# A change to a kernel

A Trainium2 kernel in Tile for eight cores. Each change is traced through the code before it is run; then its result is given, and at the end why.

## The inputs

From the reference program:

~~~python
kernel_name = 'mk_xattn_ffn_d1_seqx_r4_f18d63'
~~~

The reference program's inputs, by name, type and shape, before any split over the cores:

~~~text
x: bfloat16 [32, 112, 256]
ctx_1024: bfloat16 [32, 375, 256]
L0_xattn_ln_l_w: bfloat16 [256]
L0_xattn_ln_l_b: bfloat16 [256]
L0_xattn_ln_c_w: bfloat16 [256]
L0_xattn_ln_c_b: bfloat16 [256]
L0_xattn_Wq: bfloat16 [256, 1024]
L0_xattn_Wkv: bfloat16 [256, 2048]
L0_xattn_Wo: bfloat16 [1024, 256]
L0_xattn_bo: bfloat16 [256]
L0_ffn_w1_w: bfloat16 [1024, 256]
L0_ffn_w1_s: bfloat16 [1024]
L0_ffn_w2_w: bfloat16 [1024, 256]
L0_ffn_w2_s: bfloat16 [1024]
L0_ffn_h1_w: bfloat16 [1024, 1024]
L0_ffn_h1_s: bfloat16 [1024]
L0_ffn_h2_w: bfloat16 [1024, 1024]
L0_ffn_h2_s: bfloat16 [1024]
L0_ffn_w3_w: bfloat16 [256, 1024]
L0_ffn_w3_s: bfloat16 [256]
~~~

## The kernel

This version passes the check below.

~~~python
import concourse.bass as bass
import concourse.tile as tile
from concourse import mybir
from concourse.masks import make_identity
from concourse.kernels.custom_comms.mesh import tile_mesh_allgather_device
BF = mybir.dt.bfloat16
F32 = mybir.dt.float32
ACT = mybir.ActivationFunctionType
ALU = mybir.AluOpType
AX = mybir.AxisListType
PSUM = bass.MemoryType.PSUM
NB = 4
N = 112
S = 375
SP_ = 125
D = 256
H = 16
DH = 64
INNER = 1024
HID = 1024
EPS = 1e-5
CLIP = 11.0
GROUPS = [list(range(8))]
def input_shard_spec():
    b = (("core_a", "core_b", "hbm"), None, None)
    return {"x": b, "ctx_1024": b}
def kernel(tc, ins, outs):
    nc = tc.nc
    x, ctx = ins["x"], ins["ctx_1024"]
    Wq, Wkv, Wo = ins["L0_xattn_Wq"], ins["L0_xattn_Wkv"], ins["L0_xattn_Wo"]
    out = outs[0]
    with (
        tc.tile_pool(name="const", bufs=1) as cp,
        tc.tile_pool(name="work", bufs=2) as wp,
        tc.tile_pool(name="small", bufs=4) as sp,
        tc.tile_pool(name="ps_proj", bufs=3, space=PSUM) as pproj,
        tc.tile_pool(name="ps_s", bufs=2, space=PSUM) as pss,
        tc.tile_pool(name="ps_o", bufs=1, space=PSUM) as pso,
    ):
        ctx_sb = []
        for b in range(NB):
            ctx_t = cp.tile([SP_, 3, D], BF, name=f"ctx{b}")
            ctx_sb.append(ctx_t)
        x_sb = cp.tile([N, NB, D], BF, name="x_sb")
        wq = cp.tile([128, 2, INNER], BF, name="wq")
        wkv = cp.tile([128, 2, 2 * INNER], BF, name="wkv")
        wo = cp.tile([128, 8, D], BF, name="wo")
        vec_sb = cp.tile([40, 128], BF, name="vec_sb")
        bo_bc = cp.tile([N, D], BF, name="bo_bc")
        s3_bc = cp.tile([N, D], BF, name="s3_bc")
        nc.sync.dma_start(out=ctx_sb[0][:], in_=ctx[0].rearrange("(p j) d -> p j d", j=3))
        nc.sync.dma_start(out=x_sb[:], in_=x[:, :, :].rearrange("b n d -> n b d"))
        wkv_v = Wkv[:, :].rearrange("(k p) o -> p k o", p=128)
        nc.scalar.dma_start(out=wkv[:, :, 0:INNER], in_=wkv_v[:, :, 0:INNER])
        nc.scalar.dma_start(out=wq[:], in_=Wq[:, :].rearrange("(k p) o -> p k o", p=128))
        nc.scalar.dma_start(out=wkv[:, :, INNER:], in_=wkv_v[:, :, INNER:])
        row = 0
        vec_rows = {}
        for nm in ["L0_xattn_ln_c_w", "L0_xattn_ln_c_b", "L0_xattn_ln_l_w", "L0_xattn_ln_l_b",
                   "L0_ffn_w1_s", "L0_ffn_w2_s", "L0_ffn_h1_s", "L0_ffn_h2_s"]:
            n = ins[nm].shape[0] // 128
            nc.gpsimd.dma_start(out=vec_sb[row:row + n, :], in_=ins[nm][:].rearrange("(r p) -> r p", p=128))
            vec_rows[nm] = row
            row += n
        for b in range(1, NB):
            nc.sync.dma_start(out=ctx_sb[b][:], in_=ctx[b].rearrange("(p j) d -> p j d", j=3))
        nc.sync.dma_start(out=wo[:], in_=Wo[:, :].rearrange("(j p) o -> p j o", p=128))
        nc.sync.dma_start(out=bo_bc[:], in_=ins["L0_xattn_bo"][:].unsqueeze(0).to_broadcast([N, D]))
        nc.sync.dma_start(out=s3_bc[:], in_=ins["L0_ffn_w3_s"][:].unsqueeze(0).to_broadcast([N, D]))
        ident = cp.tile([128, 128], BF, name="ident")
        make_identity(nc, ident[:])
        nhalf = cp.tile([128, 4], F32, name="nhalf")
        nc.gpsimd.memset(nhalf[:], -0.5)
        vaug = [cp.tile([128, 3, H, DH + 1], BF, name=f"vaug{i}") for i in range(2)]
        for t in vaug:
            nc.gpsimd.memset(t[:, :, :, DH:DH + 1], 1.0)
        NPB = 4
        pbuf = [cp.tile([N, 4, 384], BF, name=f"pbuf{i}") for i in range(NPB)]
        ptb = [cp.tile([128, 12 * N + 16], BF, name=f"ptb{i}") for i in range(NPB)]
        for t in pbuf:
            nc.gpsimd.memset(t[:, :, S:384], 0.0)
        for t in ptb:
            nc.gpsimd.memset(t[:, 12 * N:], 0.0)
        def psum1(dt=F32, n=512):
            return pproj.tile([128, n], dt, name="pj")
        vps = psum1(BF, 1024)
        nc.tensor.transpose(vps[:, 0:40], vec_sb[:], ident[0:40, 0:40])
        vec = cp.tile([128, 40], F32, name="vec")
        nc.vector.tensor_copy(vec[:], vps[:, 0:40])
        def col(nm, k):
            r = vec_rows[nm] + k
            return vec[:, r:r + 1]
        w1T = cp.tile([128, 2, HID], BF, name="w1T")
        w2T = cp.tile([128, 2, HID], BF, name="w2T")
        h1T = cp.tile([128, 8, HID], BF, name="h1T")
        h2T = cp.tile([128, 8, HID], BF, name="h2T")
        w3T = cp.tile([128, 8, D], BF, name="w3T")
        def wt_pieces():
            for t, nm in ((w1T, "L0_ffn_w1_w"), (w2T, "L0_ffn_w2_w")):
                yield t[:], ins[nm][:, :]
            for t, nm in ((h1T, "L0_ffn_h1_w"), (h2T, "L0_ffn_h2_w")):
                for r in range(0, HID, 256):
                    yield t[:, :, r:r + 256], ins[nm][r:r + 256, :]
            yield w3T[:], ins["L0_ffn_w3_w"][:, :]
        pieces = list(wt_pieces())
        def load_piece():
            if pieces:
                o, i = pieces.pop(0)
                nc.sync.dma_start_transpose(out=o, in_=i)
        def ln_stats(src, rows, nt, mul, add, name):
            st = sp.tile([128, 4, 6], F32, name="st")
            mv = sp.tile([128, 4, 2], F32, name="mv")
            for j in range(nt):
                nc.vector.bn_stats(st[:rows, j, :], src(j))
                nc.vector.bn_aggr(mv[:rows, j, :], st[:rows, j, :])
            ve = sp.tile([128, 4], F32, name="ve")
            nc.gpsimd.tensor_scalar(ve[:rows, :nt], mv[:rows, 0:nt, 1], mul, add, ALU.mult, ALU.add)
            rs = sp.tile([128, 4], F32, name="rs")
            nc.gpsimd.tensor_tensor(rs[:rows, :nt], ve[:rows, :nt], nhalf[:rows, :nt], ALU.pow)
            nm = sp.tile([128, 4], F32, name="nm")
            nc.vector.scalar_tensor_tensor(nm[:rows, :nt], mv[:rows, 0:nt, 0], -1.0, rs[:rows, :nt], ALU.mult, ALU.mult)
            return rs, nm
        def ctx_prep(b):
            src = ctx_sb[b]
            rs, nm = ln_stats(lambda j: src[:, j, :], SP_, 3, 1.0, EPS, "c")
            z = wp.tile([SP_, 3, D], BF, name="cz")
            eng = nc.vector if b == 0 else nc.gpsimd
            for j in range(3):
                eng.tensor_scalar(z[:, j, :], src[:, j, :], rs[:SP_, j:j + 1], nm[:SP_, j:j + 1], ALU.mult, ALU.add)
            cT = wp.tile([128, 2, S], BF, name="cT")
            for k in range(2):
                tp = psum1(BF, 1024)
                for j in range(3):
                    nc.tensor.transpose(tp[:, j * SP_ + j:j * SP_ + j + SP_], z[:, j, k * 128:(k + 1) * 128], ident[0:SP_, 0:SP_])
                nc.vector.tensor_scalar(
                    cT[:, k, :].rearrange("p (j s) -> p j s", j=3),
                    tp[:, 0:378].rearrange("p (j s) -> p j s", j=3)[:, :, 0:SP_],
                    col("L0_xattn_ln_c_w", k), col("L0_xattn_ln_c_b", k), ALU.mult, ALU.add)
            return cT
        qT = cp.tile([128, 8, NB, N], BF, name="qT")
        xb = cp.tile([N, NB, D], F32, name="xb")
        def q_prep():
            rs, nm = ln_stats(lambda j: x_sb[:, j, :], N, NB, 1.0 + EPS, EPS * EPS, "q")
            z = wp.tile([N, NB, D], BF, name="xz")
            for j in range(NB):
                nc.vector.tensor_scalar(z[:, j, :], x_sb[:, j, :], rs[:N, j:j + 1], nm[:N, j:j + 1], ALU.mult, ALU.add)
            lT = wp.tile([128, 2, NB * N], BF, name="lT")
            for k in range(2):
                tp = psum1(BF, 1024)
                for j in range(NB):
                    nc.tensor.transpose(tp[:, j * N:(j + 1) * N], z[:, j, k * 128:(k + 1) * 128], ident[0:N, 0:N])
                nc.vector.tensor_scalar(lT[:, k, :], tp[:, 0:NB * N], col("L0_xattn_ln_l_w", k), col("L0_xattn_ln_l_b", k), ALU.mult, ALU.add)
            for m in range(8):
                ps = psum1()
                for k in range(2):
                    nc.tensor.matmul(ps[:, 0:NB * N], lhsT=wq[:, k, m * 128:(m + 1) * 128], rhs=lT[:, k, :], start=(k == 0), stop=(k == 1))
                nc.scalar.activation(qT[:, m, :, :].rearrange("p b n -> p (b n)"), ps[:, 0:NB * N], ACT.Copy, scale=DH ** -0.5)
            for j in range(NB):
                nc.gpsimd.tensor_tensor(xb[:, j, :], x_sb[:, j, :], bo_bc[:], ALU.add)
        x1 = cp.tile([N, NB, D], F32, name="x1")
        zT = cp.tile([128, 2, NB, N], BF, name="zT")
        gcount = [0]
        def attention(b, cT):
            kT = wp.tile([128, 8, S], BF, name="kT")
            va = vaug[b % 2]
            for m in range(8):
                ps = psum1()
                for k in range(2):
                    nc.tensor.matmul(ps[:, 0:S], lhsT=wkv[:, k, m * 128:(m + 1) * 128], rhs=cT[:, k, :], start=(k == 0), stop=(k == 1))
                nc.scalar.copy(kT[:, m, :], ps[:, 0:S])
            if b == 0:
                q_prep()
            rows = [128, 128, S - 256]
            for c in range(3):
                r = rows[c]
                for hf in range(2):
                    ps = psum1()
                    for k in range(2):
                        nc.tensor.matmul(ps[:r, :], lhsT=cT[:, k, c * 128:c * 128 + r], rhs=wkv[:, k, INNER + hf * 512:INNER + (hf + 1) * 512], start=(k == 0), stop=(k == 1))
                    nc.scalar.copy(va[:r, c, hf * 8:(hf + 1) * 8, 0:DH], ps[:r, :].rearrange("p (h d) -> p h d", d=DH))
            o_sb = wp.tile([N, INNER], BF, name="o_sb")
            for g in range(4):
                gi = gcount[0] % NPB
                gcount[0] += 1
                P, PT = pbuf[gi], ptb[gi]
                for pr in range(2):
                    m = g * 2 + pr
                    sps = pss.tile([N, 2, 512], F32, name="sps")
                    for hh in range(2):
                        nc.tensor.matmul(sps[:, hh, 0:S], lhsT=qT[hh * 64:(hh + 1) * 64, m, b, :], rhs=kT[hh * 64:(hh + 1) * 64, m, :], start=True, stop=True)
                    nmx = sp.tile([N, 2], F32, name="nmx")
                    nc.vector.tensor_reduce(nmx[:], sps[:, :, 0:S], axis=AX.X, op=ALU.max, negate=True)
                    bias = sp.tile([N, 2], F32, name="bias")
                    nc.vector.tensor_scalar(bias[:], nmx[:], -CLIP, CLIP, ALU.max, ALU.min)
                    low = sp.tile([N, 2], F32, name="low")
                    nc.scalar.activation(low[:], bias[:], ACT.Exp, bias=-CLIP)
                    for hh in range(2):
                        ph = P[:, pr * 2 + hh, 0:S]
                        nc.scalar.activation(ph, sps[:, hh, 0:S], ACT.Exp, bias=bias[:, hh:hh + 1])
                    for hh in range(2):
                        ph = P[:, pr * 2 + hh, 0:S]
                        nc.vector.tensor_scalar(ph, ph, 1.0, low[:, hh:hh + 1], ALU.min, ALU.max)
                nc.sync.dma_start_transpose(out=PT[:, 0:12 * N].rearrange("p (c n) -> p c n", n=N), in_=P[:].rearrange("p h s -> p (h s)"))
                load_piece()
                ops = pso.tile([128, 4, DH + 1], F32, name="ops")
                for hh in range(4):
                    for c in range(3):
                        r = rows[c]
                        o0 = (hh * 3 + c) * N
                        nc.tensor.matmul(ops[:, hh, :], lhsT=PT[:r, o0:o0 + 128], rhs=va[:r, c, g * 4 + hh, :], start=(c == 0), stop=(c == 2))
                rc = sp.tile([N, 4], F32, name="rc")
                nc.vector.reciprocal(rc[:], ops[:N, :, DH])
                nc.vector.tensor_tensor(
                    o_sb[:, g * 256:(g + 1) * 256].rearrange("p (h d) -> p h d", d=DH),
                    ops[:N, :, 0:DH], rc[:].unsqueeze(2).to_broadcast([N, 4, DH]), ALU.mult)
            oT = wp.tile([128, 8, N], BF, name="oT")
            nc.sync.dma_start_transpose(out=oT[:], in_=o_sb[:])
            ps = psum1()
            for j in range(8):
                nc.tensor.matmul(ps[:N, 0:D], lhsT=oT[:, j, :], rhs=wo[:, j, :], start=(j == 0), stop=(j == 7))
            nc.vector.tensor_tensor(x1[:, b, :], ps[:N, 0:D], xb[:, b, :], ALU.add)
            rs, nm = ln_stats(lambda j: x1[:, b, :], N, 1, 1.0, EPS, "f")
            z = wp.tile([N, D], BF, name="fz")
            nc.vector.tensor_scalar(z[:], x1[:, b, :], rs[:N, 0:1], nm[:N, 0:1], ALU.mult, ALU.add)
            tp = psum1(BF, 1024)
            for k in range(2):
                nc.tensor.transpose(tp[:, k * N:(k + 1) * N], z[:, k * 128:(k + 1) * 128], ident[0:N, 0:N])
            nc.vector.tensor_copy(zT[:, :, b, :], tp[:, 0:2 * N].rearrange("p (k n) -> p k n", k=2))
        T = 2 * N
        def ffn(half):
            zt = zT[:, :, half * 2:half * 2 + 2, :].rearrange("p k b n -> p k (b n)")
            hT = wp.tile([128, 8, T], BF, name="hT")
            for m in range(8):
                ps = psum1()
                for w, off in ((w1T, 0), (w2T, T)):
                    for k in range(2):
                        nc.tensor.matmul(ps[:, off:off + T], lhsT=w[:, k, m * 128:(m + 1) * 128], rhs=zt[:, k, :], start=(k == 0), stop=(k == 1))
                a = sp.tile([128, T], F32, name="sil")
                nc.scalar.activation(a[:], ps[:, 0:T], ACT.Silu, scale=col("L0_ffn_w1_s", m))
                nc.vector.scalar_tensor_tensor(hT[:, m, :], ps[:, T:2 * T], col("L0_ffn_w2_s", m), a[:], ALU.mult, ALU.mult)
            for w, nm in ((h1T, "L0_ffn_h1_s"), (h2T, "L0_ffn_h2_s")):
                h2 = wp.tile([128, 8, T], BF, name="hT")
                for m in range(8):
                    ps = psum1()
                    for k in range(8):
                        nc.tensor.matmul(ps[:, 0:T], lhsT=w[:, k, m * 128:(m + 1) * 128], rhs=hT[:, k, :], start=(k == 0), stop=(k == 7))
                    nc.scalar.activation(h2[:, m, :], ps[:, 0:T], ACT.Gelu, scale=col(nm, m))
                hT = h2
            y = wp.tile([N, 2, D], BF, name="y")
            for j in range(2):
                ps = psum1()
                for k in range(8):
                    nc.tensor.matmul(ps[:N, 0:D], lhsT=hT[:, k, j * N:(j + 1) * N], rhs=w3T[:, k, :], start=(k == 0), stop=(k == 7))
                t = sp.tile([N, D], F32, name="yt")
                nc.vector.tensor_tensor(t[:], ps[:N, 0:D], s3_bc[:], ALU.mult)
                nc.vector.tensor_tensor(y[:, j, :], t[:], x1[:, half * 2 + j, :], ALU.add)
            return y
        def gather(half, y):
            ev = cp.tile([N, 8, 2 * D], BF, name=f"ev{half}")
            tile_mesh_allgather_device(tc, ev[:], y[:].rearrange("p b d -> p (b d)"), "R p f -> S p R f", replica_groups=GROUPS)
            o = out[:, :, :].rearrange("(r b) n d -> n r b d", b=NB)
            for j in range(2):
                nc.sync.dma_start(out=o[:, :, half * 2 + j, :], in_=ev[:, :, j * D:(j + 1) * D])
        for b in range(NB):
            cT = ctx_prep(b)
            attention(b, cT)
        while pieces:
            load_piece()
        y0 = ffn(0)
        y1 = ffn(1)
        gather(0, y0)
        gather(1, y1)
~~~

## The check

Each version is built for the chip and then run in the instruction-level simulator with its race detector on. The run must end, and the outputs must be finite and agree with the reference within bounds. A version can fail by a data race, a semaphore race, a deadlock, NaN or inf, wrong values, a read of memory that it has not written, or a refusal by the build. The simulator fills memory that was never written with NaN and refuses most reads of bytes that still belong to an earlier tile. Tile gives a tile its slot at its first write; tiles of one tag take their slots in the order in which the code first writes them, while other ready work may be reordered; a deadlock over slots is found when the kernel is built.

## Change 1, to the kernel above

~~~diff
--- before.py
+++ after.py
@@ -37,10 +37,7 @@
         tc.tile_pool(name="ps_s", bufs=2, space=PSUM) as pss,
         tc.tile_pool(name="ps_o", bufs=1, space=PSUM) as pso,
     ):
-        ctx_sb = []
-        for b in range(NB):
-            ctx_t = cp.tile([SP_, 3, D], BF, name=f"ctx{b}")
-            ctx_sb.append(ctx_t)
+        ctx_sb = [cp.tile([SP_, 3, D], BF, name=f"ctx{b}") for b in range(NB)]
         x_sb = cp.tile([N, NB, D], BF, name="x_sb")
         wq = cp.tile([128, 2, INNER], BF, name="wq")
         wkv = cp.tile([128, 2, 2 * INNER], BF, name="wkv")
@@ -48,12 +45,24 @@
         vec_sb = cp.tile([40, 128], BF, name="vec_sb")
         bo_bc = cp.tile([N, D], BF, name="bo_bc")
         s3_bc = cp.tile([N, D], BF, name="s3_bc")
-        nc.sync.dma_start(out=ctx_sb[0][:], in_=ctx[0].rearrange("(p j) d -> p j d", j=3))
+        wkv_v = Wkv[:, :].rearrange("(k p) o -> p k o", p=128)
+        def load_ctx(b):
+            nc.sync.dma_start(out=ctx_sb[b][:], in_=ctx[b].rearrange("(p j) d -> p j d", j=3))
+        load_ctx(0)
+        nc.scalar.dma_start(out=wkv[:, :, 0:INNER], in_=wkv_v[:, :, 0:INNER])
         nc.sync.dma_start(out=x_sb[:], in_=x[:, :, :].rearrange("b n d -> n b d"))
-        wkv_v = Wkv[:, :].rearrange("(k p) o -> p k o", p=128)
-        nc.scalar.dma_start(out=wkv[:, :, 0:INNER], in_=wkv_v[:, :, 0:INNER])
         nc.scalar.dma_start(out=wq[:], in_=Wq[:, :].rearrange("(k p) o -> p k o", p=128))
-        nc.scalar.dma_start(out=wkv[:, :, INNER:], in_=wkv_v[:, :, INNER:])
+        load_ctx(1)
+        nc.sync.dma_start(out=wkv[:, :, INNER:], in_=wkv_v[:, :, INNER:])
+        load_ctx(2)
+        load_ctx(3)
+        nc.sync.dma_start(out=wo[:], in_=Wo[:, :].rearrange("(j p) o -> p j o", p=128))
+        nc.sync.dma_start(out=bo_bc[:], in_=ins["L0_xattn_bo"][:].unsqueeze(0).to_broadcast([N, D]))
+        nc.sync.dma_start(out=s3_bc[:], in_=ins["L0_ffn_w3_s"][:].unsqueeze(0).to_broadcast([N, D]))
+        ident = cp.tile([128, 128], BF, name="ident")
+        make_identity(nc, ident[:])
+        nhalf = cp.tile([128, 4], F32, name="nhalf")
+        nc.gpsimd.memset(nhalf[:], -0.5)
         row = 0
         vec_rows = {}
         for nm in ["L0_xattn_ln_c_w", "L0_xattn_ln_c_b", "L0_xattn_ln_l_w", "L0_xattn_ln_l_b",
@@ -62,31 +71,24 @@
             nc.gpsimd.dma_start(out=vec_sb[row:row + n, :], in_=ins[nm][:].rearrange("(r p) -> r p", p=128))
             vec_rows[nm] = row
             row += n
-        for b in range(1, NB):
-            nc.sync.dma_start(out=ctx_sb[b][:], in_=ctx[b].rearrange("(p j) d -> p j d", j=3))
-        nc.sync.dma_start(out=wo[:], in_=Wo[:, :].rearrange("(j p) o -> p j o", p=128))
-        nc.sync.dma_start(out=bo_bc[:], in_=ins["L0_xattn_bo"][:].unsqueeze(0).to_broadcast([N, D]))
-        nc.sync.dma_start(out=s3_bc[:], in_=ins["L0_ffn_w3_s"][:].unsqueeze(0).to_broadcast([N, D]))
-        ident = cp.tile([128, 128], BF, name="ident")
-        make_identity(nc, ident[:])
-        nhalf = cp.tile([128, 4], F32, name="nhalf")
-        nc.gpsimd.memset(nhalf[:], -0.5)
         vaug = [cp.tile([128, 3, H, DH + 1], BF, name=f"vaug{i}") for i in range(2)]
-        for t in vaug:
-            nc.gpsimd.memset(t[:, :, :, DH:DH + 1], 1.0)
         NPB = 4
         pbuf = [cp.tile([N, 4, 384], BF, name=f"pbuf{i}") for i in range(NPB)]
         ptb = [cp.tile([128, 12 * N + 16], BF, name=f"ptb{i}") for i in range(NPB)]
-        for t in pbuf:
-            nc.gpsimd.memset(t[:, :, S:384], 0.0)
-        for t in ptb:
-            nc.gpsimd.memset(t[:, 12 * N:], 0.0)
+        def memsets():
+            for t in vaug:
+                nc.gpsimd.memset(t[:, :, :, DH:DH + 1], 1.0)
+            for t in pbuf:
+                nc.gpsimd.memset(t[:, :, S:384], 0.0)
+            for t in ptb:
+                nc.gpsimd.memset(t[:, 12 * N:], 0.0)
         def psum1(dt=F32, n=512):
             return pproj.tile([128, n], dt, name="pj")
-        vps = psum1(BF, 1024)
-        nc.tensor.transpose(vps[:, 0:40], vec_sb[:], ident[0:40, 0:40])
         vec = cp.tile([128, 40], F32, name="vec")
-        nc.vector.tensor_copy(vec[:], vps[:, 0:40])
+        def vec_prep():
+            vps = psum1(BF, 1024)
+            nc.tensor.transpose(vps[:, 0:40], vec_sb[:], ident[0:40, 0:40])
+            nc.vector.tensor_copy(vec[:], vps[:, 0:40])
         def col(nm, k):
             r = vec_rows[nm] + k
             return vec[:, r:r + 1]
@@ -95,19 +97,16 @@
         h1T = cp.tile([128, 8, HID], BF, name="h1T")
         h2T = cp.tile([128, 8, HID], BF, name="h2T")
         w3T = cp.tile([128, 8, D], BF, name="w3T")
-        def wt_pieces():
-            for t, nm in ((w1T, "L0_ffn_w1_w"), (w2T, "L0_ffn_w2_w")):
-                yield t[:], ins[nm][:, :]
-            for t, nm in ((h1T, "L0_ffn_h1_w"), (h2T, "L0_ffn_h2_w")):
-                for r in range(0, HID, 256):
-                    yield t[:, :, r:r + 256], ins[nm][r:r + 256, :]
-            yield w3T[:], ins["L0_ffn_w3_w"][:, :]
-        pieces = list(wt_pieces())
+        pieces = [(w1T[:], ins["L0_ffn_w1_w"][:, :]), (w2T[:], ins["L0_ffn_w2_w"][:, :])]
+        for t, nm in ((h1T, "L0_ffn_h1_w"), (h2T, "L0_ffn_h2_w")):
+            for r in range(0, HID, 256):
+                pieces.append((t[:, :, r:r + 256], ins[nm][r:r + 256, :]))
+        pieces.append((w3T[:], ins["L0_ffn_w3_w"][:, :]))
         def load_piece():
             if pieces:
                 o, i = pieces.pop(0)
                 nc.sync.dma_start_transpose(out=o, in_=i)
-        def ln_stats(src, rows, nt, mul, add, name):
+        def ln_stats(src, rows, nt, mul, add):
             st = sp.tile([128, 4, 6], F32, name="st")
             mv = sp.tile([128, 4, 2], F32, name="mv")
             for j in range(nt):
@@ -117,156 +116,269 @@
             nc.gpsimd.tensor_scalar(ve[:rows, :nt], mv[:rows, 0:nt, 1], mul, add, ALU.mult, ALU.add)
             rs = sp.tile([128, 4], F32, name="rs")
             nc.gpsimd.tensor_tensor(rs[:rows, :nt], ve[:rows, :nt], nhalf[:rows, :nt], ALU.pow)
+            return mv, rs
+        def ln_apply(eng, z, src, mv, rs, rows, nt):
+            if eng is nc.vector:
+                for j in range(nt):
+                    eng.tensor_scalar(z(j), src(j), mv[:rows, j, 0:1], rs[:rows, j:j + 1], ALU.subtract, ALU.mult)
+                return
             nm = sp.tile([128, 4], F32, name="nm")
-            nc.vector.scalar_tensor_tensor(nm[:rows, :nt], mv[:rows, 0:nt, 0], -1.0, rs[:rows, :nt], ALU.mult, ALU.mult)
-            return rs, nm
-        def ctx_prep(b):
+            eng.tensor_scalar(nm[:rows, :nt], mv[:rows, 0:nt, 0], -1.0, None, ALU.mult)
+            eng.tensor_tensor(nm[:rows, :nt], nm[:rows, :nt], rs[:rows, :nt], ALU.mult)
+            for j in range(nt):
+                eng.tensor_scalar(z(j), src(j), rs[:rows, j:j + 1], nm[:rows, j:j + 1], ALU.mult, ALU.add)
+        cz, cT = {}, {}
+        def ctx_ln(b):
             src = ctx_sb[b]
-            rs, nm = ln_stats(lambda j: src[:, j, :], SP_, 3, 1.0, EPS, "c")
-            z = wp.tile([SP_, 3, D], BF, name="cz")
-            eng = nc.vector if b == 0 else nc.gpsimd
-            for j in range(3):
-                eng.tensor_scalar(z[:, j, :], src[:, j, :], rs[:SP_, j:j + 1], nm[:SP_, j:j + 1], ALU.mult, ALU.add)
-            cT = wp.tile([128, 2, S], BF, name="cT")
+            mv, rs = ln_stats(lambda j: src[:, j, :], SP_, 3, 1.0, EPS)
+            cz[b] = wp.tile([SP_, 3, D], BF, name="cz")
+            ln_apply(nc.vector if b == 0 else nc.gpsimd, lambda j: cz[b][:, j, :], lambda j: src[:, j, :], mv, rs, SP_, 3)
+        def ctx_tr(b):
+            cT[b] = wp.tile([128, 2, S], BF, name="cT")
             for k in range(2):
                 tp = psum1(BF, 1024)
                 for j in range(3):
-                    nc.tensor.transpose(tp[:, j * SP_ + j:j * SP_ + j + SP_], z[:, j, k * 128:(k + 1) * 128], ident[0:SP_, 0:SP_])
+                    nc.tensor.transpose(tp[:, j * 126:j * 126 + SP_], cz[b][:, j, k * 128:(k + 1) * 128], ident[0:SP_, 0:SP_])
                 nc.vector.tensor_scalar(
-                    cT[:, k, :].rearrange("p (j s) -> p j s", j=3),
+                    cT[b][:, k, :].rearrange("p (j s) -> p j s", j=3),
                     tp[:, 0:378].rearrange("p (j s) -> p j s", j=3)[:, :, 0:SP_],
                     col("L0_xattn_ln_c_w", k), col("L0_xattn_ln_c_b", k), ALU.mult, ALU.add)
-            return cT
         qT = cp.tile([128, 8, NB, N], BF, name="qT")
         xb = cp.tile([N, NB, D], F32, name="xb")
-        def q_prep():
-            rs, nm = ln_stats(lambda j: x_sb[:, j, :], N, NB, 1.0 + EPS, EPS * EPS, "q")
-            z = wp.tile([N, NB, D], BF, name="xz")
-            for j in range(NB):
-                nc.vector.tensor_scalar(z[:, j, :], x_sb[:, j, :], rs[:N, j:j + 1], nm[:N, j:j + 1], ALU.mult, ALU.add)
-            lT = wp.tile([128, 2, NB * N], BF, name="lT")
+        xz = cp.tile([N, NB, D], BF, name="xz")
+        lT = cp.tile([128, 2, NB * N], BF, name="lT")
+        def q_ln():
+            mv, rs = ln_stats(lambda j: x_sb[:, j, :], N, NB, 1.0 + EPS, EPS * EPS)
+            ln_apply(nc.vector, lambda j: xz[:, j, :], lambda j: x_sb[:, j, :], mv, rs, N, NB)
+        def q_tr():
             for k in range(2):
                 tp = psum1(BF, 1024)
                 for j in range(NB):
-                    nc.tensor.transpose(tp[:, j * N:(j + 1) * N], z[:, j, k * 128:(k + 1) * 128], ident[0:N, 0:N])
+                    nc.tensor.transpose(tp[:, j * N:(j + 1) * N], xz[:, j, k * 128:(k + 1) * 128], ident[0:N, 0:N])
                 nc.vector.tensor_scalar(lT[:, k, :], tp[:, 0:NB * N], col("L0_xattn_ln_l_w", k), col("L0_xattn_ln_l_b", k), ALU.mult, ALU.add)
-            for m in range(8):
-                ps = psum1()
-                for k in range(2):
-                    nc.tensor.matmul(ps[:, 0:NB * N], lhsT=wq[:, k, m * 128:(m + 1) * 128], rhs=lT[:, k, :], start=(k == 0), stop=(k == 1))
-                nc.scalar.activation(qT[:, m, :, :].rearrange("p b n -> p (b n)"), ps[:, 0:NB * N], ACT.Copy, scale=DH ** -0.5)
+        def q_unit(m):
+            ps = psum1()
+            for k in range(2):
+                nc.tensor.matmul(ps[:, 0:NB * N], lhsT=wq[:, k, m * 128:(m + 1) * 128], rhs=lT[:, k, :], start=(k == 0), stop=(k == 1))
+            nc.vector.tensor_scalar(qT[:, m, :, :].rearrange("p b n -> p (b n)"), ps[:, 0:NB * N], DH ** -0.5, None, ALU.mult)
+        def xb_prep():
             for j in range(NB):
                 nc.gpsimd.tensor_tensor(xb[:, j, :], x_sb[:, j, :], bo_bc[:], ALU.add)
         x1 = cp.tile([N, NB, D], F32, name="x1")
         zT = cp.tile([128, 2, NB, N], BF, name="zT")
-        gcount = [0]
-        def attention(b, cT):
-            kT = wp.tile([128, 8, S], BF, name="kT")
-            va = vaug[b % 2]
-            for m in range(8):
-                ps = psum1()
-                for k in range(2):
-                    nc.tensor.matmul(ps[:, 0:S], lhsT=wkv[:, k, m * 128:(m + 1) * 128], rhs=cT[:, k, :], start=(k == 0), stop=(k == 1))
-                nc.scalar.copy(kT[:, m, :], ps[:, 0:S])
-            if b == 0:
-                q_prep()
-            rows = [128, 128, S - 256]
-            for c in range(3):
-                r = rows[c]
-                for hf in range(2):
-                    ps = psum1()
-                    for k in range(2):
-                        nc.tensor.matmul(ps[:r, :], lhsT=cT[:, k, c * 128:c * 128 + r], rhs=wkv[:, k, INNER + hf * 512:INNER + (hf + 1) * 512], start=(k == 0), stop=(k == 1))
-                    nc.scalar.copy(va[:r, c, hf * 8:(hf + 1) * 8, 0:DH], ps[:r, :].rearrange("p (h d) -> p h d", d=DH))
-            o_sb = wp.tile([N, INNER], BF, name="o_sb")
-            for g in range(4):
-                gi = gcount[0] % NPB
-                gcount[0] += 1
-                P, PT = pbuf[gi], ptb[gi]
-                for pr in range(2):
-                    m = g * 2 + pr
-                    sps = pss.tile([N, 2, 512], F32, name="sps")
-                    for hh in range(2):
-                        nc.tensor.matmul(sps[:, hh, 0:S], lhsT=qT[hh * 64:(hh + 1) * 64, m, b, :], rhs=kT[hh * 64:(hh + 1) * 64, m, :], start=True, stop=True)
-                    nmx = sp.tile([N, 2], F32, name="nmx")
-                    nc.vector.tensor_reduce(nmx[:], sps[:, :, 0:S], axis=AX.X, op=ALU.max, negate=True)
-                    bias = sp.tile([N, 2], F32, name="bias")
-                    nc.vector.tensor_scalar(bias[:], nmx[:], -CLIP, CLIP, ALU.max, ALU.min)
-                    low = sp.tile([N, 2], F32, name="low")
-                    nc.scalar.activation(low[:], bias[:], ACT.Exp, bias=-CLIP)
-                    for hh in range(2):
-                        ph = P[:, pr * 2 + hh, 0:S]
-                        nc.scalar.activation(ph, sps[:, hh, 0:S], ACT.Exp, bias=bias[:, hh:hh + 1])
-                    for hh in range(2):
-                        ph = P[:, pr * 2 + hh, 0:S]
-                        nc.vector.tensor_scalar(ph, ph, 1.0, low[:, hh:hh + 1], ALU.min, ALU.max)
-                nc.sync.dma_start_transpose(out=PT[:, 0:12 * N].rearrange("p (c n) -> p c n", n=N), in_=P[:].rearrange("p h s -> p (h s)"))
+        rows = [128, 128, S - 256]
+        kT, osb, oT, fz = {}, {}, {}, {}
+        def k_unit(b, m):
+            if m == 0:
+                kT[b] = wp.tile([128, 8, S], BF, name="kT")
+            ps = psum1()
+            for k in range(2):
+                nc.tensor.matmul(ps[:, 0:S], lhsT=wkv[:, k, m * 128:(m + 1) * 128], rhs=cT[b][:, k, :], start=(k == 0), stop=(k == 1))
+            nc.scalar.copy(kT[b][:, m, :], ps[:, 0:S])
+        def v_unit(b, c, hf):
+            r = rows[c]
+            ps = psum1()
+            for k in range(2):
+                nc.tensor.matmul(ps[:r, :], lhsT=cT[b][:, k, c * 128:c * 128 + r], rhs=wkv[:, k, INNER + hf * 512:INNER + (hf + 1) * 512], start=(k == 0), stop=(k == 1))
+            nc.scalar.copy(vaug[b % 2][:r, c, hf * 8:(hf + 1) * 8, 0:DH], ps[:r, :].rearrange("p (h d) -> p h d", d=DH))
+        sps, scl, bias = {}, {}, {}
+        def qk(i):
+            b, m = divmod(i, 8)
+            sps[i] = pss.tile([N, 2, 512], F32, name="sps")
+            for hh in range(2):
+                nc.tensor.matmul(sps[i][:, hh, 0:S], lhsT=qT[hh * 64:(hh + 1) * 64, m, b, :], rhs=kT[b][hh * 64:(hh + 1) * 64, m, :], start=True, stop=True)
+        def rowmax(i):
+            scl[i] = wp.tile([N, 2, S + 1], F32, name="scl")
+            mx = sp.tile([N, 2], F32, name="mx")
+            for hh in range(2):
+                nc.vector.tensor_scalar(scl[i][:, hh, 0:S], sps[i][:, hh, 0:S], -CLIP, None, ALU.max, ALU.max, accum_out=mx[:, hh:hh + 1])
+            bias[i] = sp.tile([N, 2], F32, name="bias")
+            nc.vector.tensor_scalar(bias[i][:], mx[:], CLIP, -1.0, ALU.min, ALU.mult)
+        def pgroup(i):
+            return (i // 2) % NPB
+        def exps(i):
+            P = pbuf[pgroup(i)]
+            for hh in range(2):
+                nc.scalar.activation(P[:, (i % 2) * 2 + hh, 0:S], scl[i][:, hh, 0:S], ACT.Exp, bias=bias[i][:, hh:hh + 1])
+        def clip(i):
+            P = pbuf[pgroup(i)][:, (i % 2) * 2:(i % 2) * 2 + 2, 0:S]
+            nc.vector.tensor_scalar(P, P, 1.0, None, ALU.min)
+            if i % 2:
+                g = pgroup(i)
+                nc.sync.dma_start_transpose(out=ptb[g][:, 0:12 * N].rearrange("p (c n) -> p c n", n=N), in_=pbuf[g][:].rearrange("p h s -> p (h s)"))
                 load_piece()
-                ops = pso.tile([128, 4, DH + 1], F32, name="ops")
-                for hh in range(4):
-                    for c in range(3):
-                        r = rows[c]
-                        o0 = (hh * 3 + c) * N
-                        nc.tensor.matmul(ops[:, hh, :], lhsT=PT[:r, o0:o0 + 128], rhs=va[:r, c, g * 4 + hh, :], start=(c == 0), stop=(c == 2))
-                rc = sp.tile([N, 4], F32, name="rc")
-                nc.vector.reciprocal(rc[:], ops[:N, :, DH])
-                nc.vector.tensor_tensor(
-                    o_sb[:, g * 256:(g + 1) * 256].rearrange("p (h d) -> p h d", d=DH),
-                    ops[:N, :, 0:DH], rc[:].unsqueeze(2).to_broadcast([N, 4, DH]), ALU.mult)
-            oT = wp.tile([128, 8, N], BF, name="oT")
-            nc.sync.dma_start_transpose(out=oT[:], in_=o_sb[:])
+        def pv(b, g):
+            PT, va = ptb[(b * 4 + g) % NPB], vaug[b % 2]
+            if g == 0:
+                osb[b] = wp.tile([N, INNER], BF, name="o_sb")
+            ops = pso.tile([128, 4, DH + 1], F32, name="ops")
+            for hh in range(4):
+                for c in range(3):
+                    r = rows[c]
+                    o0 = (hh * 3 + c) * N
+                    nc.tensor.matmul(ops[:, hh, :], lhsT=PT[:r, o0:o0 + 128], rhs=va[:r, c, g * 4 + hh, :], start=(c == 0), stop=(c == 2))
+            rc = sp.tile([N, 4], F32, name="rc")
+            nc.vector.reciprocal(rc[:], ops[:N, :, DH])
+            nc.vector.tensor_tensor(
+                osb[b][:, g * 256:(g + 1) * 256].rearrange("p (h d) -> p h d", d=DH),
+                ops[:N, :, 0:DH], rc[:].unsqueeze(2).to_broadcast([N, 4, DH]), ALU.mult)
+        def o_tr(b):
+            oT[b] = wp.tile([128, 8, N], BF, name="oT")
+            if b < NB - 1:
+                nc.sync.dma_start_transpose(out=oT[b][:], in_=osb[b][:])
+            else:
+                tp = psum1(BF, 1024)
+                for j in range(8):
+                    nc.tensor.transpose(tp[:, j * N:(j + 1) * N], osb[b][:, j * 128:(j + 1) * 128], ident[0:N, 0:N])
+                nc.vector.tensor_copy(oT[b][:].rearrange("p j n -> p (j n)"), tp[:, 0:8 * N])
+        def wo_ln(b):
             ps = psum1()
             for j in range(8):
-                nc.tensor.matmul(ps[:N, 0:D], lhsT=oT[:, j, :], rhs=wo[:, j, :], start=(j == 0), stop=(j == 7))
+                nc.tensor.matmul(ps[:N, 0:D], lhsT=oT[b][:, j, :], rhs=wo[:, j, :], start=(j == 0), stop=(j == 7))
             nc.vector.tensor_tensor(x1[:, b, :], ps[:N, 0:D], xb[:, b, :], ALU.add)
-            rs, nm = ln_stats(lambda j: x1[:, b, :], N, 1, 1.0, EPS, "f")
-            z = wp.tile([N, D], BF, name="fz")
-            nc.vector.tensor_scalar(z[:], x1[:, b, :], rs[:N, 0:1], nm[:N, 0:1], ALU.mult, ALU.add)
+            mv, rs = ln_stats(lambda j: x1[:, b, :], N, 1, 1.0, EPS)
+            fz[b] = wp.tile([N, D], BF, name="fz")
+            ln_apply(nc.vector if b == NB - 1 else nc.gpsimd, lambda j: fz[b][:], lambda j: x1[:, b, :], mv, rs, N, 1)
+        def z_tr(b):
             tp = psum1(BF, 1024)
             for k in range(2):
-                nc.tensor.transpose(tp[:, k * N:(k + 1) * N], z[:, k * 128:(k + 1) * 128], ident[0:N, 0:N])
+                nc.tensor.transpose(tp[:, k * N:(k + 1) * N], fz[b][:, k * 128:(k + 1) * 128], ident[0:N, 0:N])
             nc.vector.tensor_copy(zT[:, :, b, :], tp[:, 0:2 * N].rearrange("p (k n) -> p k n", k=2))
         T = 2 * N
-        def ffn(half):
-            zt = zT[:, :, half * 2:half * 2 + 2, :].rearrange("p k b n -> p k (b n)")
-            hT = wp.tile([128, 8, T], BF, name="hT")
-            for m in range(8):
-                ps = psum1()
-                for w, off in ((w1T, 0), (w2T, T)):
-                    for k in range(2):
-                        nc.tensor.matmul(ps[:, off:off + T], lhsT=w[:, k, m * 128:(m + 1) * 128], rhs=zt[:, k, :], start=(k == 0), stop=(k == 1))
-                a = sp.tile([128, T], F32, name="sil")
-                nc.scalar.activation(a[:], ps[:, 0:T], ACT.Silu, scale=col("L0_ffn_w1_s", m))
-                nc.vector.scalar_tensor_tensor(hT[:, m, :], ps[:, T:2 * T], col("L0_ffn_w2_s", m), a[:], ALU.mult, ALU.mult)
-            for w, nm in ((h1T, "L0_ffn_h1_s"), (h2T, "L0_ffn_h2_s")):
-                h2 = wp.tile([128, 8, T], BF, name="hT")
-                for m in range(8):
-                    ps = psum1()
-                    for k in range(8):
-                        nc.tensor.matmul(ps[:, 0:T], lhsT=w[:, k, m * 128:(m + 1) * 128], rhs=hT[:, k, :], start=(k == 0), stop=(k == 7))
-                    nc.scalar.activation(h2[:, m, :], ps[:, 0:T], ACT.Gelu, scale=col(nm, m))
-                hT = h2
-            y = wp.tile([N, 2, D], BF, name="y")
-            for j in range(2):
-                ps = psum1()
-                for k in range(8):
-                    nc.tensor.matmul(ps[:N, 0:D], lhsT=hT[:, k, j * N:(j + 1) * N], rhs=w3T[:, k, :], start=(k == 0), stop=(k == 7))
-                t = sp.tile([N, D], F32, name="yt")
-                nc.vector.tensor_tensor(t[:], ps[:N, 0:D], s3_bc[:], ALU.mult)
-                nc.vector.tensor_tensor(y[:, j, :], t[:], x1[:, half * 2 + j, :], ALU.add)
-            return y
-        def gather(half, y):
-            ev = cp.tile([N, 8, 2 * D], BF, name=f"ev{half}")
-            tile_mesh_allgather_device(tc, ev[:], y[:].rearrange("p b d -> p (b d)"), "R p f -> S p R f", replica_groups=GROUPS)
+        hA, hB, hC, raw, ys = {}, {}, {}, {}, {}
+        def f1_unit(f, m):
+            if m == 0:
+                hA[f] = wp.tile([128, 8, T], BF, name="hT")
+            zt = zT[:, :, f * 2:f * 2 + 2, :].rearrange("p k b n -> p k (b n)")
+            ps = psum1()
+            for w, off in ((w1T, 0), (w2T, T)):
+                for k in range(2):
+                    nc.tensor.matmul(ps[:, off:off + T], lhsT=w[:, k, m * 128:(m + 1) * 128], rhs=zt[:, k, :], start=(k == 0), stop=(k == 1))
+            a = sp.tile([128, T], F32, name="sil")
+            nc.scalar.activation(a[:], ps[:, 0:T], ACT.Tanh, scale=sh1[:, m:m + 1])
+            u = sp.tile([128, T], F32, name="silu")
+            nc.vector.scalar_tensor_tensor(u[:], a[:], 1.0, ps[:, 0:T], ALU.add, ALU.mult)
+            nc.vector.scalar_tensor_tensor(hA[f][:, m, :], ps[:, T:2 * T], sg[:, m:m + 1], u[:], ALU.mult, ALU.mult)
+        sh1 = cp.tile([128, 8], F32, name="sh1")
+        sg = cp.tile([128, 8], F32, name="sg")
+        def s_prep():
+            r1, r2 = vec_rows["L0_ffn_w1_s"], vec_rows["L0_ffn_w2_s"]
+            nc.gpsimd.tensor_scalar(sh1[:], vec[:, r1:r1 + 8], 0.5, None, ALU.mult)
+            nc.gpsimd.tensor_tensor(sg[:], sh1[:], vec[:, r2:r2 + 8], ALU.mult)
+        def mm8(w, src, m):
+            ps = psum1()
+            for k in range(8):
+                nc.tensor.matmul(ps[:, 0:T], lhsT=w[:, k, m * 128:(m + 1) * 128], rhs=src[:, k, :], start=(k == 0), stop=(k == 7))
+            return ps
+        def h1_raw(f, m):
+            if m == 0:
+                raw[f] = cp.tile([128, 8, T], F32, name="raw")
+            ps = mm8(h1T, hA[f], m)
+            nc.scalar.activation(raw[f][:, m, :], ps[:, 0:T], ACT.Copy, scale=col("L0_ffn_h1_s", m))
+        def h1_gelu(f, c):
+            if c == 0:
+                hB[f] = wp.tile([128, 8, T], BF, name="hT")
+            nc.scalar.activation(hB[f][:, 2 * c:2 * c + 2, :], raw[f][:, 2 * c:2 * c + 2, :], ACT.Gelu)
+        def h_unit(f, m, w, nm, src, dst):
+            if m == 0:
+                dst[f] = wp.tile([128, 8, T], BF, name="hT")
+            ps = mm8(w, src[f], m)
+            nc.scalar.activation(dst[f][:, m, :], ps[:, 0:T], ACT.Gelu, scale=col(nm, m))
+        def w3_unit(f, j):
+            if j == 0:
+                ys[f] = wp.tile([N, 2, D], BF, name="y")
+            ps = psum1()
+            for k in range(8):
+                nc.tensor.matmul(ps[:N, 0:D], lhsT=hC[f][:, k, j * N:(j + 1) * N], rhs=w3T[:, k, :], start=(k == 0), stop=(k == 7))
+            t = sp.tile([N, D], F32, name="yt")
+            nc.vector.tensor_tensor(t[:], ps[:N, 0:D], s3_bc[:], ALU.mult)
+            nc.vector.tensor_tensor(ys[f][:, j, :], t[:], x1[:, f * 2 + j, :], ALU.add)
+        def gather(f):
+            ev = cp.tile([N, 8, 2 * D], BF, name=f"ev{f}")
+            tile_mesh_allgather_device(tc, ev[:], ys[f][:].rearrange("p b d -> p (b d)"), "R p f -> S p R f", replica_groups=GROUPS)
             o = out[:, :, :].rearrange("(r b) n d -> n r b d", b=NB)
             for j in range(2):
-                nc.sync.dma_start(out=o[:, :, half * 2 + j, :], in_=ev[:, :, j * D:(j + 1) * D])
+                nc.sync.dma_start(out=o[:, :, f * 2 + j, :], in_=ev[:, :, j * D:(j + 1) * D])
+        fill = {}
+        def at(slot, fn, *a):
+            fill.setdefault(slot, []).append((fn, a))
+        for p in range(6):
+            at(p, k_unit, 0, p + 2)
+            at(p, q_unit, p + 2)
+        for c in range(3):
+            at(c + 1, v_unit, 0, c, 0)
+            at(c + 1, v_unit, 0, c, 1)
+        at(0, ctx_ln, 1)
+        at(2, ctx_tr, 1)
+        at(1, xb_prep)
+        at(1, s_prep)
+        for b in range(1, NB):
+            u = [(k_unit, (b, m)) for m in range(8)] + [(v_unit, (b, c, hf)) for c in range(3) for hf in range(2)]
+            sl = [3, 4, 4, 5, 5, 5, 6, 6, 6, 6, 7, 7, 7, 7] if b == 1 else [0, 0, 1, 1, 2, 2, 3, 3, 4, 4, 5, 5, 6, 6]
+            for (fn, a), s0 in zip(u, sl):
+                at((b - 1) * 8 + s0, fn, *a)
+            if b + 1 < NB:
+                at((b - 1) * 8 + 4, ctx_ln, b + 1)
+                at((b - 1) * 8 + 7, ctx_tr, b + 1)
         for b in range(NB):
-            cT = ctx_prep(b)
-            attention(b, cT)
-        while pieces:
-            load_piece()
-        y0 = ffn(0)
-        y1 = ffn(1)
-        gather(0, y0)
-        gather(1, y1)
+            for g in range(4):
+                at(8 * b + 2 * g + 4, pv, b, g)
+            at(8 * b + 10, o_tr, b)
+            if b < NB - 1:
+                at(8 * b + 13, wo_ln, b)
+                at(8 * b + 15, z_tr, b)
+        for m in range(8):
+            at(24 + m // 2, f1_unit, 0, m)
+        for m in range(8):
+            at(28 + m // 2, h1_raw, 0, m)
+        engines = {mybir.EngineType.PE, mybir.EngineType.Activation, mybir.EngineType.DVE, mybir.EngineType.Pool, mybir.EngineType.SP}
+        with tc.manual_schedule(engines=engines):
+            ctx_ln(0)
+            q_ln()
+            vec_prep()
+            ctx_tr(0)
+            q_tr()
+            memsets()
+            for m in range(2):
+                k_unit(0, m)
+                q_unit(m)
+                qk(m)
+            rowmax(0)
+            NS = 8 * NB
+            for i in range(NS):
+                exps(i)
+                if i + 1 < NS:
+                    rowmax(i + 1)
+                clip(i)
+                for fn, a in fill.get(i, []):
+                    fn(*a)
+                if i + 2 < NS:
+                    qk(i + 2)
+            while pieces:
+                load_piece()
+            for c in range(4):
+                h1_gelu(0, c)
+            pv(3, 2)
+            for m in range(2):
+                h_unit(0, m, h2T, "L0_ffn_h2_s", hB, hC)
+            pv(3, 3)
+            h_unit(0, 2, h2T, "L0_ffn_h2_s", hB, hC)
+            o_tr(3)
+            h_unit(0, 3, h2T, "L0_ffn_h2_s", hB, hC)
+            h_unit(0, 4, h2T, "L0_ffn_h2_s", hB, hC)
+            wo_ln(3)
+            for m in range(5, 8):
+                h_unit(0, m, h2T, "L0_ffn_h2_s", hB, hC)
+            w3_unit(0, 0)
+            z_tr(3)
+            w3_unit(0, 1)
+            gather(0)
+            for m in range(8):
+                f1_unit(1, m)
+            for m in range(8):
+                h_unit(1, m, h1T, "L0_ffn_h1_s", hA, hB)
+            for m in range(8):
+                h_unit(1, m, h2T, "L0_ffn_h2_s", hB, hC)
+            for j in range(2):
+                w3_unit(1, j)
+            gather(1)
~~~

### Trace

1. Hunks in diff order.
   - Loads: `ctx_sb` becomes a list comprehension; `wkv[:, :, INNER:]` moves to the sync queue; constants are built earlier.
   - `memsets()` and `vec_prep()` become functions called later.
   - LN: `ln_stats` returns `mv, rs`; `ln_apply` is new; `xz`, `lT` move to the const pool.
   - Attention is cut into `k_unit`, `v_unit`, `q_unit`, `qk`, `rowmax`, `exps`, `clip`, `pv`, `o_tr`, `wo_ln`, `z_tr`. New tags are `scl` (work) and `mx` (small); `nmx` and `low` go.
   - FFN: SiLU through Tanh with `sh1`, `sg`, tag `silu`; `raw` [128,8,224] F32.
   - Order: a `fill` table run under `tc.manual_schedule` for five engines.

2. PSUM banks. `pj` is 2 KiB × 3, `sps` is 4 KiB × 2, `ops` takes one bank: 3 + 4 + 1 = 8. Unchanged. `o_tr(3)` writes 8·112 = 896 bf16, 1792 B, inside its `pj` bank.

3. SBUF bytes per partition.
   - Const: ctx 6144, x_sb 2048, wq 4096, wkv 8192, wo 4096, vec_sb/bo/s3/ident/nhalf 1552, vaug 12480, pbuf 12288, ptb 10880, vec 160, w1T+w2T 8192, h1T+h2T 32768, w3T 4096, qT 7168, xb 4096, xz 2048, lT 1792, x1 4096, zT 1792, sh1+sg 64, raw 7168, ev 16384. Sum 151600.
   - Work: 2·(1536+1500+3008+6000+2048+1792+512+3584+1024) = 42008.
   - Small: 4·(96+32+16·4+8·2+896·2+1024) = 12096.
   - Total 205704, and rounding to 32 B adds about half a KiB. The Trainium skill's SBUF page gives about 208 KiB usable, 212992 B. It fits by some 6 KiB; any buffer inside the gather helper is not printed.

4. Is K/Q ready for `qk`? Before the loop m = 0, 1 are built and `qk(0)`, `qk(1)` run. Slot p builds k and q of m = p+2, then `qk(p+2)` follows the fill. For b=1 the slots are [3,4,4,5,5,5,6,6], so kT[1] is complete by slot 6, where `qk(8)` is issued. For b=2 pairs come at 8 to 11, `qk(16)` at 14. For b=3, 16 to 19, `qk(24)` at 22. All precede their reads.

5. Is `cT` ready? `ctx_ln(1)` is at 0, `ctx_tr(1)` at 2, first `k_unit(1,0)` at 3. `ctx_tr(2)` is at 7, use at 8; `ctx_tr(3)` at 15, use at 16. With two slots, cT[2] reuses cT[0], last read by `v_unit(0,…)` at slot 3. cT[3] reuses cT[1], last read at slot 7. kT[2] (slot 8) needs kT[0], last read by `qk(7)` at i=5; kT[3] (slot 16) needs `qk(15)` at i=13. cz[2] needs `ctx_tr(0)`, already done.

6. Scores pipeline. Can `sps`/`scl` slots close a cycle? `qk(i+2)` takes sps[i]'s slot, whose only reader is `rowmax(i)`, written earlier. `rowmax(i+1)` takes scl[i-1]'s slot, read by `exps(i-1)`, also earlier. DVE has `rowmax(i+1)` ahead of `clip(i)`, and `clip(i)` waits only on `exps(i)`, which waits on `rowmax(i)`. Every wait points backward in the written order. `bias` has four slots with one or two alive.

7. Values of the softmax. `scl = max(s,-11)`; `mx` is its row maximum through the accumulator; `bias = -min(mx,11)`. The old form clamped the exponential below at `exp(bias-11)`; max(s,-11)+bias gives the same floor before the exponential. `clip` supplies the cap 1.0. The two forms agree. The operands are `None, ALU.max, ALU.max, accum_out=…`: the second operator acts as the reduction if the builder so reads it. That reading is unprinted. Input is one PSUM tensor, outputs are SBUF; legal by the skill's PSUM page. Column 375 of `scl` is neither written nor read.

8. `pv` timing. `clip(8b+2g+1)` issues the transpose, `pv(b,g)` is at 8b+2g+4. The same `pbuf`/`ptb` is rewritten 8 trips after its previous use, while `pv` is 3 after the transpose. v for b=0 is at slots 1 to 3, before `pv(0,0)` at 4. vaug[0] for b=2 is rewritten from slot 12; `pv(0,3)` was at 10. b=3 writes vaug[1] from 20; `pv(1,3)` was at 18. For b=3, `pv` slots are 28, 30, 32, 34; NS is 32, so the last two never fire from `fill`, but `pv(3, 2)` and `pv(3, 3)` are called by hand, as are `o_tr(3)`, `wo_ln(3)` and `z_tr(3)`.

9. Are pads written? `memsets()` precedes the loop and covers `pbuf[:, :, 375:384]`, `ptb[:, 1344:]` and the ones column. `pv` reads at most 1232+128 = 1360 = 12·112+16. Covered.

10. LN. Vector form is (x − mean)·rs; the Pool form builds nm = −mean·rs with no PSUM operand. `xb_prep` at slot 1 precedes `wo_ln(0)` at 13. `s_prep` at slot 1 reads `vec`, written by `vec_prep()`.

11. FFN. `f1_unit(0,·)` starts at 24; `z_tr(0)` is at 15 and `z_tr(1)` at 23. Eleven weight pieces go out on odd i, ending at i=21. `u=(tanh+1)·x1`, `hA = x2·(0.5·s1·s2)·u`, which equals silu(s1·x1)·s2·x2. Each instruction has one PSUM input. `ACT.Copy` with a [128,1] `scale=col(...)`: the skill's ScalarE table page says per-partition pointers work whichever table is read.

12. `hT` slots in write order: hA0, hB0, hC0, hA1, hB1, hC1. hC0 needs hA0, whose last reader `h1_raw(0,7)` is at slot 31. hA1 needs hB0, finished with `h_unit(0,7)`; hB1 needs hC0, finished with `w3_unit(0,1)`; hC1 needs hA1, finished. `raw` is allocated once. No cycle.

13. `o_tr(3)` by PE gives oT[p,j,n] = osb[n, j·128+p], as the DMA form does, and all reads follow. `fz`, `oT`, `o_sb` have lifetimes under two batches.

14. `gather(0)` now comes before `f1_unit(1,…)` and inside the manual schedule. Could it stall in-order engines? It needs only ys[0], done by `w3_unit(0,1)`, and every core runs the same order, so a peer reaches its send without needing this core's later work. This core's last DMA transpose feeds `pv(3,3)`, which `wo_ln(3)` and `z_tr(3)` follow before the gather in program order. The helper's own waits are not printed.

15. Weighing. No missing write, slot cycle or value change was found. The riskiest new access is the rewrite of `scl` over two slots, closed by `exps(i-1)` standing before `rowmax(i + 1)`. Residual doubt sits with the accumulator form, the 6 KiB of free SBUF and the gather under manual scheduling. The forecast is a pass.

Verdict before the run: it passes the check (chance of passing: 77 in 100).

### Result

The version passed the check.

## Why change 1 passed

A near version was refused by the build:

~~~text
ValueError: Not enough space for pool "small" with 12.25 kb per partition, max_allocated=0 in MemoryType.SB. There was 11.71875 kb per partition left
Pool allocated at kernel.py:42
~~~

From that version to this one:

~~~diff
--- before.py
+++ after.py
@@ -273,5 +273,5 @@
         def h1_raw(f, m):
             if m == 0:
-                raw[f] = wp.tile([128, 8, T], F32, name="raw")
+                raw[f] = cp.tile([128, 8, T], F32, name="raw")
             ps = mm8(h1T, hA[f], m)
             nc.scalar.activation(raw[f][:, m, :], ps[:, 0:T], ACT.Copy, scale=col("L0_ffn_h1_s", m))
~~~

The easiest place to break was SBUF space, and the line that holds it is `raw[f] = cp.tile([128, 8, T], F32, name="raw")`. With T = 224 one copy is 8·224·4 = 7168 B per partition. The pool `const` has `bufs=1`, so the kernel pays for one copy. In the near version the same tile came from `wp`, whose `bufs=2` reserves two copies, 14336 B.

The message then reads 12.25 kb needed by `small` and 11.71875 kb left, a shortage of 0.53125 KiB (544 B). The move returns 7168 B, which leaves 18.71875 KiB for `small` and 6.46875 KiB after it. The rule, that a tag reserves `bufs` slots of its largest tile, comes from Tile's pools; the limit shows in the message.

One slot is enough by the code. `h1_raw` is scheduled only as `at(28 + m // 2, h1_raw, 0, m)`, and the second half goes through `h_unit(1, m, h1T, "L0_ffn_h1_s", hA, hB)`, so `raw` is allocated once and read by `h1_gelu(0, c)`.

The order of work holds too: `exps(i)` precedes `rowmax(i + 1)`, and tiles are rewritten after their last reads in the written order. The pass settles nothing about a chip.

The trace in hindsight. The forecast was right. Step 3 decided it: its 205704 B plus about half a KiB of rounding agrees with the message to within about 160 B, and its 12096 B for `small` becomes 12544 B (12.25 KiB) after rounding. Step 15 names `scl` as the riskiest access; the near run shows that space was tight.

Step 5 is false in "last read by `v_unit(0,…)` at slot 3": `k_unit(0, 7)` reads `cT[0]` at slot 5, through `at(p, k_unit, 0, p + 2)` with p = 5. `ctx_tr(2)` is at slot 7, so the conclusion stands.

Steps 7 and 14 rested on the unprinted accumulator form and gather helper. The result settles both doubts for the simulator, and the 6 KiB of space for the build.

To carry over. When a change adds a large tile under a new tag to a nearly full SBUF, multiply its bytes by the `bufs` of that tag (here that of the pool it joins), and check from the calls that it is allocated only once, or is rewritten only after its last reads in the written order, before giving it a single slot.
